# A change to a kernel

A Trainium2 kernel in Tile for eight cores. Each change is traced through the code before it is run; then its result is given, and at the end why.

## The inputs

From the reference program:

~~~python
kernel_name = 'mk_flamingo_gated_d2_seqx_r4_9e6c19'
~~~

The reference program's inputs, by name, type and shape, before any split over the cores:

~~~text
x: bfloat16 [4, 512, 256]
ctx_2048: bfloat16 [4, 512, 512]
g_xattn: bfloat16 [2]
g_ffn: bfloat16 [2]
L0_xattn_w_qkv: bfloat16 [768, 256]
L0_xattn_w_proj: bfloat16 [256, 256]
L0_xattn_b_proj: bfloat16 [256]
L0_ffn_Win: bfloat16 [256, 64]
L0_ffn_bin_: bfloat16 [64]
L0_ffn_W1: bfloat16 [64, 16]
L0_ffn_b1: bfloat16 [64, 16]
L0_ffn_W2: bfloat16 [64, 16]
L0_ffn_b2: bfloat16 [64]
L0_ffn_Wout: bfloat16 [64, 256]
L0_ffn_bout: bfloat16 [256]
L1_xattn_Wq: bfloat16 [256, 1024]
L1_xattn_Wkv: bfloat16 [512, 2048]
L1_xattn_null_kv: bfloat16 [2, 64]
L1_xattn_Wout: bfloat16 [1024, 256]
L1_xattn_ln_scale: bfloat16 [256]
L1_xattn_ln_bias: bfloat16 [256]
L1_ffn_Wg: bfloat16 [256, 8]
L1_ffn_bg: bfloat16 [8]
L1_ffn_W1: bfloat16 [8, 256, 1024]
L1_ffn_W2: bfloat16 [8, 1024, 256]
L1_ffn_W3: bfloat16 [8, 256, 1024]
~~~

## The kernel

This version passes the check below. Parts that the changes do not touch are left out, as marked.

~~~python
from contextlib import ExitStack
import concourse.bass as bass
import concourse.tile as tile
from concourse import mybir, masks
from concourse.dve_ops import TENSOR_MUL_SAT
BF = mybir.dt.bfloat16
F32 = mybir.dt.float32
FH = mybir.dt.float16
I32 = mybir.dt.int32
U32 = mybir.dt.uint32
ACT = mybir.ActivationFunctionType
ALU = mybir.AluOpType
AX = mybir.AxisListType
ET = mybir.EngineType
PAIR = ("core_a", "core_b")
Z_LO, Z_HI = 1e-20, 1e30
BFMAX = 3.3895313892515355e38
GROUPS = [(0, 7), (7, 14), (14, 16)]
FORCE = False
SAFE = True
def input_shard_spec():
    return {"x": (PAIR, None, None), "ctx_2048": (PAIR, None, None)}
def forward(tc, ins, mine, outer, psO, psM, safe, open_exchange=None):
    nc = tc.nc
    DT = BF if safe else FH
    es = ExitStack()
    cst = es.enter_context(tc.sbuf_pool(name="cst", bufs=1))
    wk = es.enter_context(tc.sbuf_pool(name="wk", bufs=1))
    sm = es.enter_context(tc.sbuf_pool(name="sm", bufs=4))
    att_cm = tc.sbuf_pool(name="att", bufs=1)
    at = att_cm.__enter__()
# ... lines 32 to 34 left out
    psS = psS_cm.__enter__()
    mm = nc.tensor.matmul
    pe, ac, dv, gp = nc.tensor, nc.scalar, nc.vector, nc.gpsimd
    region = ExitStack()
    region.enter_context(tc.manual_schedule(engines={ET.PE, ET.Activation, ET.Pool}))
    zw = cst.tile([128, 512], BF, name="zw")
    dv.memset(zw[:], 0.0)
    split = [False]
    flip = [0]
    def mtag(bulk=False):
        if split[0]:
            return "m1" if bulk else "m0"
        flip[0] ^= 1
        return f"m{flip[0]}"
    def warm(k):
        if safe:
            return
        pt = psM.tile([128, 512], F32, name="pwarm", tag=mtag())
        for _ in range(k):
            mm(pt[:], zw[:, 0:128], zw[:], start=True, stop=True, skip_group_check=True)
# ... lines 55 to 57 left out
    xin = cst.tile([128, 4, 256], BF, name="xin")
    ctx = ea.tile([128, 4, 512], BF, name="ctx")
    wqkv = ea.tile([128, 6, 256], BF, name="wqkv")
    wpr = ea.tile([128, 2, 256], BF, name="wpr")
    gg = cst.tile([128, 4], BF, name="gg")
# ... lines 63 to 66 left out
    ac.dma_start(out=wqkv[:, 0:2, :], in_=wsrc[:, 0:2, :])
    ac.dma_start(out=ctx[:, :, 0:256], in_=csrc[:, :, 0:256])
    nc.sync.dma_start(out=ctx[:, :, 256:512], in_=csrc[:, :, 256:512])
    nc.sync.dma_start(out=wqkv[:, 2:6, :], in_=wsrc[:, 2:6, :])
    zc1 = cst.tile([128, 1], F32, name="zc1")
    dv.memset(zc1[:], 0.0)
    junk = cst.tile([128, 1], F32, name="junk")
    ac.activation(junk[:], zc1[:], ACT.Exp)
    wkv = ea.tile([128, 4, 2048], BF, name="wkv")
# ... lines 76 to 80 left out
    def load(pool, name, shape, src, p0=None):
        t = pool.tile(shape, BF, name=name)
        nc.sync.dma_start(out=t[:], in_=src)
        return t
    win = load(cst, "win", [128, 2, 64], ins["L0_ffn_Win"].rearrange("(k p) m -> p k m", p=128))
    w1b = load(ea, "w1b", [64, 1024], ins["L0_ffn_W1"].rearrange("m h -> (m h)").partition_broadcast(64))
    w1k = cst.tile([65, 1024], BF, name="w1k")
# ... lines 88 to 107 left out
    vaug = at.tile([128, 8, 16, 17], BF, name="vaug")
    ident = cst.tile([128, 128], BF, name="ident")
    masks.make_identity(nc, ident[:])
    identh = cst.tile([128, 128], FH, name="identh")
    dv.tensor_copy(identh[:], ident[:])
    nhalf = cst.tile([128, 4], F32, name="nhalf")
    dv.memset(nhalf[:], -0.5)
    ones = cst.tile([128, 128], BF, name="ones")
    dv.memset(ones[:], 1.0)
    mask8 = cst.tile([128, 8], FH, name="mask8")
    mskt = cst.tile([128, 8], FH, name="mskt")
    gp.memset(mskt[:], 1.0)
    gp.affine_select(mskt[:], mskt[:], [[-16, 8]], ALU.is_ge, 0.0, base=0, channel_multiplier=1)
    gp.affine_select(mask8[:], mskt[:], [[16, 8]], ALU.is_ge, 0.0, base=15, channel_multiplier=-1)
    gp.memset(vaug[:, :, :, 16:17], 1.0)
    tg = cst.tile([128, 4], F32, name="tg")
    zall = cst.tile([128, 64], F32, name="zall")
    iof = cst.tile([128, 256], BF, name="iof")
    io8 = cst.tile([128, 8], F32, name="io8")
    ios = cst.tile([128, 2], F32, name="ios")
    onesh = cst.tile([128, 128], FH, name="onesh")
    ltrih = cst.tile([128, 128], FH, name="ltrih")
    rk0 = cst.tile([128, 256], BF, name="rk0")
    rk1 = cst.tile([128, 128], BF, name="rk1")
    def late_consts():
        gp.iota(iof[:], [[1, 256]], base=0, channel_multiplier=0, allow_small_or_imprecise_dtypes=True)
        gp.iota(io8[:], [[1, 8]], base=0, channel_multiplier=0, allow_small_or_imprecise_dtypes=True)
        gp.iota(ios[:], [[256, 2]], base=1, channel_multiplier=2, allow_small_or_imprecise_dtypes=True)
        gp.tensor_copy(onesh[:], ones[:])
        yield
        gp.affine_select(ltrih[:], onesh[:], [[1, 128]], ALU.is_gt, 0.0, base=0, channel_multiplier=-1)
        gp.tensor_tensor(rk1[:], ltrih[:], ltrih[:], ALU.add)
        gp.tensor_tensor(rk1[:], rk1[:], ident[:], ALU.add)
        yield
        gp.tensor_copy(rk0[:, 0:128], rk1[:])
        gp.tensor_scalar(rk0[:, 128:256], ones[:], 2.0, None, ALU.mult)
        yield
    def stats(src, eps):
        st = sm.tile([128, 6], F32, name="st")
        mv = sm.tile([128, 2], F32, name="mv")
        rs = sm.tile([128, 1], F32, name="rs")
        dv.bn_stats(st[:], src)
        dv.bn_aggr(mv[:], st[:])
        ve = sm.tile([128, 1], F32, name="ve")
        dv.tensor_scalar(ve[:], mv[:, 1:2], eps, None, ALU.add)
        gp.tensor_tensor(rs[:], ve[:], nhalf[:, 0:1], ALU.pow)
        return mv, rs
    def normalize(src, out, mvrs):
        mv, rs = mvrs
        dv.tensor_scalar(out, src, mv[:, 0:1], rs[:], ALU.subtract, ALU.mult)
    def transpose_to(dst_fn, srcs):
        dt = srcs[0].dtype
        pt = psM.tile([128, 8, 128], dt, name="pt", tag=mtag())
        for i, s in enumerate(srcs):
            pe.transpose(pt[:, i, :], s, (identh if dt == FH else ident)[:])
        dst_fn(pt[:, 0:len(srcs), :])
    wqT = ea.tile([128, 2, 512], BF, name="wqT")
    xn0 = ea.tile([128, 4, 256], FH, name="xn0")
    xnT = ea.tile([128, 2, 512], FH, name="xnT")
    ctxT = at.tile([128, 4, 512], BF, name="ctxT")
    qz = at.tile([128, 2, 4, 4, 128], DT, name="qz")
    kT = at.tile([128, 2, 512], DT, name="kT")
    wqT0 = ea.tile([128, 2, 256], BF, name="wqT0")
    q0 = [at.tile([128, 2, 128], DT, name=f"q0_{q}") for q in range(2)]
    def trans_wq():
        transpose_to(lambda p: ac.copy(wqT0[:], p.rearrange("p (k t) c -> p k (t c)", k=2)),
                     [wqkv[:, t, 128 * k:128 * k + 128] for k in range(2) for t in range(2)])
    def trans_wkv():
        transpose_to(lambda p: dv.tensor_copy(wqT[:], p.rearrange("p (k t) c -> p k (t c)", k=2)),
                     [wqkv[:, 2 + t, 128 * k:128 * k + 128] for k in range(2) for t in range(4)])
    def trans_ctx(c, eng):
        transpose_to(lambda p: eng(ctxT[:, c:c + 2, :], p.rearrange("p (c t) k -> p c (t k)", c=2)),
                     [ctx[:, t, 128 * (c + i):128 * (c + i) + 128] for i in range(2) for t in range(4)])
    def trans_x(tp):
        transpose_to(lambda p: dv.tensor_copy(xnT[:, :, 256 * tp:256 * tp + 256], p.rearrange("p (k t) q -> p k (t q)", k=2)),
                     [xn0[:, 2 * tp + t, 128 * k:128 * k + 128] for k in range(2) for t in range(2)])
    def q_proj(qt):
        pq = psM.tile([128, 2, 128], F32, name="pq", tag=mtag())
        for ft in range(2):
            for k in range(2):
                mm(pq[:, ft, :], wqT0[:, k, 128 * ft:128 * ft + 128], xnT[:, k, 128 * qt:128 * qt + 128], start=(k == 0), stop=(k == 1))
        dv.tensor_copy(q0[qt][:], pq[:])
    def q_mask(qt, f):
        g = f % 2
        return dv.tensor_tensor(qz[:, qt, f, :, :], q0[qt][:, f // 2, :].unsqueeze(1).to_broadcast([128, 4, 128]),
                                mask8[:, 4 * g:4 * g + 4].unsqueeze(2).to_broadcast([128, 4, 128]), ALU.mult)
# ... lines 194 to 206 left out
    wpT = cst.tile([128, 2, 256], BF, name="wpT")
    xb0 = cst.tile([128, 2, 256], BF, name="xb0")
    gsc = cst.tile([128, 256], F32, name="gsc")
    gbi = cst.tile([128, 256], F32, name="gbi")
    def prep_x():
# ... lines 212 to 219 left out
        for ft in range(2):
            pk = psM.tile([128, 512], F32, name="pk", tag=mtag())
# ... lines 222 to 225 left out
        for tp in range(2):
            pv = psM.tile([128, 2, 256], F32, name="pv", tag=mtag())
# ... lines 228 to 232 left out
    w2s = cst.tile([128, 8, 64], BF, name="w2s")
    bo = cst.tile([128, 256], F32, name="bo")
    sTf = cst.tile([65, 128], DT, name="sTf")
    dv.memset(sTf[64:65, :], 1.0)
    def prep_w():
# ... lines 238 to 248 left out
        w2t = ea.tile([128, 8, 64], BF, name="w2t")
# ... lines 250 to 256 left out
    k1T = at.tile([128, 8, 512], DT, name="k1T")
    v1 = at.tile([128, 4, 16, 65], DT, name="v1")
    wqn = cst.tile([128, 2, 16], DT, name="wqn")
    pns = {}
    nvx = cst.tile([16, 16, 65], BF, name="nvx")
    def kv1():
        gp.memset(v1[:, :, :, 64:65], 1.0)
        for b in range(2):
            for t in range(4 * b, 4 * b + 4):
                pk = psM.tile([128, 512], F32, name="pk", tag=mtag(True))
# ... lines 267 to 270 left out
            for kt in range(4):
                pk = psM.tile([128, 512], F32, name="pk", tag=mtag(True))
# ... lines 273 to 278 left out
    def nullprep():
        wqt = ea.tile([128, 2, 16, 64], DT, name="wqt")
# ... lines 281 to 289 left out
        nvt = ea.tile([16, 16, 65], BF, name="nvt")
# ... lines 291 to 296 left out
    if safe:
        idf = cst.tile([128, 128], F32, name="idf")
        dv.tensor_copy(idf[:], ident[:])
        selc = ea.tile([128, 4, 32], F32, name="selc")
# ... lines 301 to 303 left out
        selh = cst.tile([128, 16], F32, name="selh")
# ... lines 305 to 307 left out
        def neg_max_rows(mx, name):
            mp = cst.tile([128, 4, 32], F32, name="mp")
            dv.memset(mp[:], 0.0)
            for g in range(4):
                dv.tensor_scalar(mp[:, g, 0:16], mx, -1.0, None, ALU.mult)
            pm = psM.tile([128, 512], F32, name="pm", tag=mtag())
            mm(pm[:, 0:128], mp[:].rearrange("p a b -> p (a b)"), idf[:], start=True, stop=True)
            mT = cst.tile([128, 128], F32, name=name)
            dv.tensor_copy(mT[:], pm[:, 0:128])
            return mT
        def max0(qt):
            mx = cst.tile([128, 16], F32, name="mx0")
            for h in range(16):
                ft = h // 8
                S = psS.tile([128, 2, 512], F32, name="Sm", tag="s")
                q = qz[:, qt, h // 4, h % 4, :]
                mm(S[:, 0, :], q, ctxT[:, ft, :], start=True, stop=True)
                mm(S[:, 1, :], q, kT[:, ft, :], start=True, stop=True)
                dv.tensor_reduce(mx[:, h:h + 1], S[:].rearrange("p a b -> p (a b)"), AX.X, ALU.max)
            return neg_max_rows(mx[:], f"m0_{qt}")
        def max1(qt, q1):
            nl = cst.tile([128, 16], F32, name="nl")
            pn = psM.tile([128, 512], F32, name="pnm", tag=mtag())
            mm(pn[:, 0:16], pns[qt][:], idf[0:16, 0:16], start=True, stop=True)
            dv.tensor_copy(nl[:], pn[:, 0:16])
            mx = cst.tile([128, 16], F32, name="mx1")
            for t in range(8):
                for o in range(2):
                    S = psS.tile([128, 2, 512], F32, name="Sm", tag="s")
                    mm(S[:, 0, :], q1[:, t, o, :], k1T[:, t, :], start=True, stop=True)
                    dv.tensor_reduce(mx[:, 2 * t + o:2 * t + o + 1], S[:, 0, :], AX.X, ALU.max)
            dv.tensor_tensor(mx[:], mx[:], nl[:], ALU.max)
            return neg_max_rows(mx[:], f"m1_{qt}")
        M0, M1 = {}, {}
    OnL0 = {}
    OnL1 = {}
    q1s = {}
    def keys0(kt, ft):
        return ctxT[:, ft, 128 * kt:128 * kt + 128] if kt < 4 else kT[:, ft, 128 * (kt - 4):128 * (kt - 4) + 128]
    class Tile0:
        def __init__(s, qt, kp, f):
            s.qt, s.kp, s.f = qt, kp, f
        def scores(s):
            ft = s.f // 2
            s.S = psS.tile([128, 2, 512], F32, name="S", tag="s")
            for kk in range(2):
                mm(s.S[:, kk, :], keys0(2 * s.kp + kk, ft), qz[:, s.qt, s.f, :, :], start=True, stop=not safe, skip_group_check=safe)
                if safe:
                    for j in range(4):
                        h = 4 * s.f + j
                        mm(s.S[:, kk, 128 * j:128 * j + 128], selh[0:32, h:h + 1].to_broadcast([32, 128]), M0[s.qt][0:32, :],
                           start=False, stop=(j == 3), skip_group_check=True)
        def exp(s):
            s.P = at.tile([128, 2, 4, 128], BF, name="P", tag="P", bufs=3)
            ac.activation(s.P[:].rearrange("p a b c -> p (a b c)"), s.S[:].rearrange("p a b -> p (a b)"), ACT.Exp, scale=0.25)
        def av(s):
            qt, kp, f = s.qt, s.kp, s.f
            if kp == 0 and f == 0:
                O0[qt] = psO.tile([128, 16, 17], F32, name="O0", tag="o")
                mm(O0[qt][:].rearrange("p a b -> p (a b)"), zw[0:1, 0:128], zw[0:1, 0:272], start=True, stop=False, skip_group_check=True)
            O = O0[qt]
            for kk in range(2):
                for j in range(4):
                    mm(O[:, 4 * f + j, :], s.P[:, kk, j, :], vaug[:, 2 * kp + kk, 4 * f + j, :],
                       start=False, stop=(kp == 3 and f == 3 and kk == 1), skip_group_check=True)
            if kp == 3 and f == 3:
                zs = zall[:, 32 + 16 * qt:48 + 16 * qt]
                dv.tensor_copy(zs, O[:, :, 16])
                zc = sm.tile([128, 16], F32, name="zc")
                dv.reciprocal(zc[:], zs)
                OnL0[qt] = wk.tile([128, 16, 16], FH, name="On", bufs=2)
                dv.tensor_tensor(OnL0[qt][:], O[:, :, 0:16], zc[:].unsqueeze(2).to_broadcast([128, 16, 16]), ALU.mult)
    O0 = {}
    O1 = {}
    class Tile1:
        def __init__(s, qt, t):
            s.qt, s.t = qt, t
        def scores(s):
            q1 = q1s[s.qt]
            s.S = psS.tile([128, 4, 2, 128], F32, name="S1", tag="s")
            for kt in range(4):
                mm(s.S[:, kt, :, :], k1T[:, s.t, 128 * kt:128 * kt + 128], q1[:, s.t, :, :], start=True, stop=not safe, skip_group_check=safe)
                if safe:
                    for o in range(2):
                        h = 2 * s.t + o
                        mm(s.S[:, kt, o, :], selh[0:32, h:h + 1].to_broadcast([32, 128]), M1[s.qt][0:32, :],
                           start=False, stop=(o == 1), skip_group_check=True)
        def exp(s):
            if s.t == 0:
                pn = pns[s.qt]
                if safe:
                    pm = psM.tile([128, 512], F32, name="pnx", tag=mtag())
                    mm(pm[0:16, 0:128], idf[0:16, 0:16], pn[:], start=True, stop=False, skip_group_check=True)
                    mm(pm[0:16, 0:128], idf[0:16, 0:16], M1[s.qt][0:16, :], start=False, stop=True, skip_group_check=True)
                    pn = pm[0:16, 0:128]
                pnT[s.qt] = wk.tile([16, 128], BF, name="pnT")
                ac.activation(pnT[s.qt][:], pn if safe else pn[:], ACT.Exp, scale=0.125)
            s.P = at.tile([128, 4, 2, 128], BF, name="P1", tag="P", bufs=3)
            ac.activation(s.P[:].rearrange("p a b c -> p (a b c)"), s.S[:].rearrange("p a b c -> p (a b c)"), ACT.Exp, scale=0.125)
        def av(s):
            qt = s.qt
            s.open = (None, 0)
            if s.t == 0:
                OnL1[qt] = wk.tile([128, 16, 64], DT, name="On1")
            for o in range(2):
                h = 2 * s.t + o
                gi = [i for i, (a, b) in enumerate(GROUPS) if a <= h < b][0]
                a, b = GROUPS[gi]
                if h == a:
                    Ot = psO.tile([128, 512], F32, name="O1", tag="o")
                    O1[gi] = Ot
                    mm(Ot[:, 0:65 * (b - a)], pnT[qt][:], nvx[:, a:b, :], start=True, stop=False, skip_group_check=True)
                Ov = O1[gi][:, 0:65 * (b - a)].rearrange("p (h c) -> p h c", c=65)
                for kt in range(4):
                    mm(Ov[:, h - a, :], s.P[:, kt, o, :], v1[:, kt, h, :], start=False, stop=(h == b - 1 and kt == 3), skip_group_check=True)
                s.open = (gi, 65 * (b - a)) if h < b - 1 else (None, 0)
                if h == b - 1:
                    zs = zall[:, 16 * qt + a:16 * qt + b]
                    dv.tensor_copy(zs, Ov[:, :, 64])
                    zr = sm.tile([128, 7], F32, name="zr1")
                    dv.reciprocal(zr[:, 0:b - a], zs)
                    dv.tensor_tensor(OnL1[qt][:, a:b, :], Ov[:, :, 0:64], zr[:, 0:b - a].unsqueeze(2).to_broadcast([128, b - a, 64]), ALU.mult)
                    if gi < 2:
                        later(1, lambda gi=gi: out_transposes(qt, gi))
    pnT = {}
    OTs = {}
    BATCH = [(0, 3), (3, 7), (7, 8)]
    def out_transposes(qt, gi):
        if gi == 0:
            OTs[qt] = wk.tile([128, 8, 128], DT, name="OT")
        a, b = BATCH[gi]
        Onf = OnL1[qt][:].rearrange("p h d -> p (h d)")
        transpose_to(lambda p: dv.tensor_copy(OTs[qt][:, a:b, :], p), [Onf[:, 128 * k:128 * k + 128] for k in range(a, b)])
    x2bs = {}
    q1z = [at.tile([128, 8, 2, 128], DT, name=f"q1z{q}") for q in range(2)]
    for q in range(2):
        for o in range(2):
            gp.memset(q1z[q][64 - 64 * o:128 - 64 * o, :, o, :], 0.0)
    def mid(qt):
        O0T = wk.tile([128, 2, 128], FH, name="O0T")
        Of = OnL0[qt][:].rearrange("p h d -> p (h d)")
        transpose_to(lambda p: dv.tensor_copy(O0T[:], p), [Of[:, 0:128], Of[:, 128:256]])
        yield
        pp = psM.tile([128, 512], F32, name="pp", tag=mtag())
        for f in range(2):
            mm(pp[:, 0:256], O0T[:, f, :], wpT[:, f, :], start=(f == 0), stop=(f == 1))
        x1 = wk.tile([128, 256], F32, name="x1")
        dv.scalar_tensor_tensor(x1[:], pp[:, 0:256], tg[:, 0:1], xb0[:, qt, :], ALU.mult, ALU.add)
        sts = stats(x1[:], 1e-5)
        x1b = wk.tile([128, 256], F32, name="x1b")
        gp.tensor_tensor(x1b[:], x1[:], bo[:], ALU.add)
        xn = wk.tile([128, 256], FH, name="xn")
        normalize(x1[:], xn[:], sts)
# ... lines 461 to 464 left out
        xT = wk.tile([128, 2, 128], FH, name="xT")
        transpose_to(lambda p: dv.tensor_copy(xT[:], p), [xn[:, 0:128], xn[:, 128:256]])
        yield
        ps = psM.tile([128, 512], F32, name="ps", tag=mtag())
# ... lines 469 to 472 left out
        hT = wk.tile([128, 8, 128], DT, name="hT")
        for jg in range(2):
            ph = psM.tile([128, 4, 128], F32, name="ph", tag=mtag())
# ... lines 476 to 479 left out
        pg = psM.tile([128, 512], F32, name="pgf", tag=mtag())
        for j in range(8):
            mm(pg[0:64, 0:128], w2s[:, j, :], hT[:, j, :], start=(j == 0), stop=(j == 7))
        gT = wk.tile([64, 128], DT, name="gT")
        dv.tensor_scalar(gT[:], pg[0:64, 0:128], b2c[:], None, ALU.add)
        yield
        po = psM.tile([128, 512], F32, name="po", tag=mtag())
        mm(po[:, 0:256], gT[:], wo0[:], start=True, stop=True)
        x2 = wk.tile([128, 256], F32, name="x2")
        dv.scalar_tensor_tensor(x2[:], po[:, 0:256], tg[:, 2:3], x1b[:], ALU.mult, ALU.add)
        sts = stats(x2[:], 1e-5)
        x2bs[qt] = wk.tile([128, 256], F32, name="x2b", bufs=2)
        gp.tensor_tensor(x2bs[qt][:], x2[:], gbi[:], ALU.add)
        xn2 = wk.tile([128, 256], FH, name="xn2")
        normalize(x2[:], xn2[:], sts)
# ... lines 495 to 498 left out
        xT2 = wk.tile([128, 2, 128], FH, name="xT2")
        transpose_to(lambda p: dv.tensor_copy(xT2[:], p), [xn2[:, 0:128], xn2[:, 128:256]])
        yield
        q1 = q1z[qt]
        for t4 in range(2):
            pq = psM.tile([128, 4, 128], F32, name="pq1", tag=mtag())
            for t in range(4):
                for k in range(2):
                    mm(pq[:, t, :], wq1[:, k, 128 * (4 * t4 + t):128 * (4 * t4 + t) + 128], xT2[:, k, :], start=(k == 0), stop=(k == 1))
            for o in range(2):
                r = slice(64 * o, 64 * o + 64)
                (ac.copy if o else dv.tensor_copy)(q1[r, 4 * t4:4 * t4 + 4, o, :], pq[r])
            if t4 == 0:
                yield
        pn = psM.tile([128, 512], F32, name="pn", tag=mtag())
        for k in range(2):
            mm(pn[0:16, 0:128], wqn[:, k, :], xT2[:, k, :], start=(k == 0), stop=(k == 1))
        pns[qt] = wk.tile([16, 128], F32, name="pns", bufs=2)
        dv.tensor_copy(pns[qt][:], pn[0:16, 0:128])
        q1s[qt] = q1
        if safe:
            M1[qt] = max1(qt, q1)
        yield
    T = {}
    def tail(qt):
        pp = psM.tile([128, 512], F32, name="pp1", tag=mtag())
        for k in range(7):
            mm(pp[:, 0:256], OTs[qt][:, k, :], wo1[:, k, :], start=(k == 0), stop=False)
        out_transposes(qt, 2)
        mm(pp[:, 0:256], OTs[qt][:, 7, :], wo1[:, 7, :], start=False, stop=True)
        mv, rs = stats(pp[:, 0:256], 1e-6)
        a1 = wk.tile([128, 256], F32, name="a1")
        dv.scalar_tensor_tensor(a1[:], pp[:, 0:256], mv[:, 0:1], gsc[:], ALU.subtract, ALU.mult)
        x3 = wk.tile([128, 256], F32, name="x3")
        dv.scalar_tensor_tensor(x3[:], a1[:], rs[:], x2bs[qt][:], ALU.mult, ALU.add)
        yield
        X = wk.tile([128, 256], FH, name="X", bufs=2)
        normalize(x3[:], X[:], stats(x3[:], 1e-5))
        yield
        XT = wk.tile([128, 2, 128], FH, name="XT")
        transpose_to(lambda p: dv.tensor_copy(XT[:], p), [X[:, 0:128], X[:, 128:256]])
        x3b = wk.tile([128, 256], F32, name="x3b", bufs=2)
        yield
        pl = psM.tile([128, 512], F32, name="pl", tag=mtag())
        for k in range(2):
            mm(pl[:, 0:8], XT[:, k, :], wg[:, k, :], start=(k == 0), stop=(k == 1))
        lg = sm.tile([128, 8], F32, name="lg")
        dv.tensor_tensor(lg[:], pl[:, 0:8], bgb[:], ALU.add)
        mx = sm.tile([128, 8], F32, name="mx")
        ix = sm.tile([128, 8], U32, name="ix")
        dv.max_with_indices(mx[:], ix[:], lg[:])
        ixf = sm.tile([128, 2], F32, name="ixf")
        dv.tensor_copy(ixf[:], ix[:, 0:2])
        oh1 = sm.tile([128, 8], F32, name="oh1")
        dv.tensor_scalar(oh1[:], io8[:], ixf[:, 0:1], None, ALU.is_equal)
        oh2 = sm.tile([128, 8], F32, name="oh2")
        dv.tensor_scalar(oh2[:], io8[:], ixf[:, 1:2], None, ALU.is_equal)
        M = sm.tile([128, 8], BF, name="M")
        dv.tensor_tensor(M[:], oh1[:], oh2[:], ALU.add)
        dm = sm.tile([128, 1], F32, name="dm")
        dv.tensor_tensor(dm[:], mx[:, 0:1], mx[:, 1:2], ALU.subtract)
        th = sm.tile([128, 1], F32, name="th")
        ac.activation(th[:], dm[:], ACT.Tanh, scale=0.5)
        yield
        w1 = sm.tile([128, 1], F32, name="w1")
        dv.tensor_scalar(w1[:], th[:], 0.5, 0.5, ALU.mult, ALU.add)
        w2 = sm.tile([128, 1], F32, name="w2")
        dv.tensor_scalar(w2[:], th[:], -0.5, 0.5, ALU.mult, ALU.add)
        w8 = sm.tile([128, 8], F32, name="w8")
        dv.tensor_scalar(w8[:], oh1[:], w1[:], None, ALU.mult)
        dv.scalar_tensor_tensor(w8[:], oh2[:], w2[:], w8[:], ALU.mult, ALU.add)
        dv.scalar_tensor_tensor(x3b[:], X[:], tg[:, 3:4], x3[:], ALU.mult, ALU.add)
        T[qt] = (X, x3b, M, w8)
        yield
    def moe():
        mo = es.enter_context(tc.sbuf_pool(name="mo", bufs=1, reuse_waits="tile"))
        X, x3b, M, w8 = ([T[q][i] for q in range(2)] for i in range(4))
        gts = [mo.tile([128, 256], BF, name=f"g{i}") for i in range(5)]
        for t in gts:
            gp.memset(t[:], 0.0)
        split[0] = True
        pc = psM.tile([128, 512], F32, name="pc", tag=mtag(True))
        for t in range(2):
            mm(pc[0:1, 0:8], ones[:, 0:1], M[t][:], start=(t == 0), stop=(t == 1))
        pr = psM.tile([128, 512], F32, name="pr", tag=mtag())
        mm(pr[:, 0:8], ltrih[:], M[0][:], start=True, stop=True, skip_group_check=True)
        mm(pr[:, 8:16], ltrih[:], M[1][:], start=True, stop=False, skip_group_check=True)
        mm(pr[:, 8:16], ones[:], M[0][:], start=False, stop=True, skip_group_check=True)
        cn = sm.tile([1, 16], I32, name="cn")
        cf = sm.tile([1, 8], F32, name="cf")
        dv.tensor_scalar(cn[:, 0:8], pc[0:1, 0:8], 1.0, 256.0, ALU.max, ALU.min)
        dv.tensor_scalar(cf[:], pc[0:1, 0:8], 128.5, 255.0, ALU.is_gt, ALU.mult)
        dv.tensor_scalar(cn[:, 8:16], cf[:], 1.0, None, ALU.add)
        WHY = "clamped to 1..256 on the vector engine"
        def load_counts(ey, o):
            _, v = nc.values_load_multi_w_load_instructions(cn[0:1, o:o + 8], engines=(ey,), min_val=1, max_val=256,
                                                            skip_runtime_bounds_check_because=WHY)
            return v
        def set_shapes(eng, o, dims):
            for i in range(0, 8, 4):
                eng.move_shape([eng.shape_register(o + i + k) for k in range(4)], dims[i:i + 4])
        pos = sm.tile([128, 2, 8], F32, name="pos")
        sw = mo.tile([128, 2, 8, 256], BF, name="sw")
        for t in range(2):
            dv.scalar_tensor_tensor(pos[:, t, :], pr[:, 8 * t:8 * t + 8], 1.0, M[t][:], ALU.add, ALU.mult)
            dv.tensor_scalar(pos[:, t, :], pos[:, t, :], -1.0, None, ALU.add)
        def gather_matrix(e):
            for t in range(2):
                (dv if e < 2 else gp).tensor_scalar(sw[:, t, e, :], iof[:], pos[:, t, e:e + 1], w8[t][:, e:e + 1], ALU.is_equal, ALU.mult)
        gather_matrix(0)
        set_shapes(pe, 0, [[(1, v)] for v in load_counts(ET.PE, 0)])
        set_shapes(ac, 0, [[(1, v)] for v in load_counts(ET.Activation, 0)])
        set_shapes(dv, 8, [[(1, v)] for v in load_counts(ET.DVE, 0)])
        po = psM.tile([128, 2, 256], F32, name="pout", tag=mtag(True))
        mm(po[:].rearrange("p a b -> p (a b)"), zw[0:1, 0:128], zw[0:1, 0:512], start=True, stop=False, skip_group_check=True)
        xsr = [mo.tile([128, 2, 256], BF, name=f"xs{i}") for i in range(3)]
        pys, ys, sTs, codes = {}, {}, {}, {}
        def gather(e):
            rp, ra = pe.shape_register(e), ac.shape_register(e)
            pg = psM.tile([128, 2, 256], F32, name="pg", tag=mtag())
            for k in range(2):
                for t in range(2):
                    mm(pg[:, k, :].shape_from_register(rp), X[t][:, 128 * k:128 * k + 128], sw[:, t, e, :].shape_from_register(rp),
                       start=(k == 0 and t == 0), stop=(k == 1 and t == 1), skip_group_check=True)
            for k in range(2):
                ac.activation(xsr[e % 3][:, k, :].shape_from_register(ra), pg[:, k, :].shape_from_register(ra), ACT.Copy)
        def scatter_matrix(e):
            pp = psM.tile([128, 512], F32, name="pcode", tag=mtag())
            mm(pp[:, 0:256], M[0][:, e:e + 1].to_broadcast([128, 128]), rk0[:], start=True, stop=False, skip_group_check=True)
            mm(pp[:, 128:256], M[1][:, e:e + 1].to_broadcast([128, 128]), rk1[:], start=False, stop=True, skip_group_check=True)
            sTs[e] = mo.tile([128, 2, 256], BF, name="sT", bufs=3)
            codes[e] = pp
        def scatter_half(e, a):
            dv.tensor_scalar(sTs[e][:, a, :], codes[e][:, 0:256], ios[:, a:a + 1], None, ALU.is_equal)
        def hidden(u):
            e, j = divmod(u, 8)
            rp, ra, rd = pe.shape_register(e), ac.shape_register(e), dv.shape_register(8 + e)
            H = psS.tile([128, 2, 256], F32, name="H", tag="h")
            for a, W in enumerate((W1, W3)):
                for k in range(2):
                    mm(H[:, a, :].shape_from_register(rp), W[e][:, k, 128 * j:128 * j + 128], xsr[e % 3][:, k, :].shape_from_register(rp),
                       start=(a == 0 and k == 0), stop=(a == 1 and k == 1), skip_group_check=True)
            s1 = mo.tile([128, 256], BF, name="s1", bufs=4)
            ac.activation(s1[:].shape_from_register(ra), H[:, 0, :].shape_from_register(ra), ACT.Silu)
            dv.custom_op(TENSOR_MUL_SAT, out=gts[u % 5][:].shape_from_register(rd), in0=s1[:].shape_from_register(rd), in1=H[:, 1, :].shape_from_register(rd), s0=BFMAX, s1=-BFMAX)
        def down(u):
            e, j = divmod(u, 8)
            if j == 0:
                pys[e] = psO.tile([128, 2, 256], F32, name="py", tag="o")
# ... lines 648 to 650 left out
            mm(py[:, 1, :].shape_from_register(r2), g[:, 128:256], w.shape_from_register(r2),
               start=False, stop=(j == 7), skip_group_check=True)
            if j == 7:
                ys[e] = mo.tile([128, 2, 256], BF, name="y", bufs=2)
                ac.copy(ys[e][:, 0, :], py[:, 0, :])
                ra2 = ac.shape_register(8 + e)
                ac.activation(ys[e][:, 1, :].shape_from_register(ra2), py[:, 1, :].shape_from_register(ra2), ACT.Copy)
        def scatter(e):
            r2 = pe.shape_register(8 + e)
            for a in range(2):
                for t in range(2):
                    o, r = po[:, t, :], ys[e][:, a, :]
                    if a == 1:
                        o, r = (v.shape_from_register(r2) for v in (o, r))
                    mm(o, sTs[e][:, a, 128 * t:128 * t + 128], r, start=False, stop=(e == 7 and a == 1 and t == 1), skip_group_check=True)
        gather_matrix(1)
        gather(0)
        LAG = 3
        for u in range(64 + LAG):
            e, j = divmod(u, 8)
            if u < 64:
                hidden(u)
                if u == 1:
                    set_shapes(pe, 8, [[(1, v)] for v in load_counts(ET.PE, 8)])
                    set_shapes(ac, 8, [[(1, v)] for v in load_counts(ET.Activation, 8)])
                if j == 0 and e < 6:
                    gather_matrix(e + 2)
            if u >= LAG:
                down(u - LAG)
# ... lines 680 to 685 left out
                    scatter_half(e, (j - 4) // 2)
                if j == 6 and e > 0:
                    scatter(e - 1)
        scatter(7)
        for t in range(2):
            res = mo.tile([128, 256], BF, name="res") if safe else mine[:, t, :]
            dv.scalar_tensor_tensor(res[:] if safe else res, po[:, t, :], tg[:, 3:4], x3b[t][:], ALU.mult, ALU.add)
            if safe:
                ac.copy(mine[:, t, :], res[:])
    due = []
    step = [0]
    def later(k, fn):
        due.append((step[0] + k, fn))
    def drain(g):
        for _ in g:
            pass
    def advance(g, k=1):
        for _ in range(k):
            next(g, None)
# ... lines 705 to 707 left out
    tiles = [Tile0(q, kp, f) for q in range(2) for kp in range(4) for f in range(4)] + [Tile1(q, t) for q in range(2) for t in range(8)]
    n = len(tiles)
    def open_late():
        early_cm.__exit__(None, None, None)
        la = es.enter_context(tc.sbuf_pool(name="late", bufs=1, side="right", reuse_waits="tile"))
        for e in range(8):
            if e >= 4:
                W3.append(load(la, f"mw3_{e}", [128, 2, 1024], ins["L1_ffn_W3"][e].rearrange("(k p) h -> p k h", p=128)))
            W2.append(load(la, f"mw2_{e}", [128, 8, 256], ins["L1_ffn_W2"][e].rearrange("(k p) d -> p k d", p=128)))
    if open_exchange is not None:
        starts_exchange = 20
    else:
        starts_exchange = None
    if safe:
        drain(gx)
        M0[0] = max0(0)
        advance(gw, 2)
# ... lines 725 to 730 left out
    for i in range(n):
        step[0] = i
        cur[0] = starts.get(i, cur[0])
        if i == 36:
            drain(gk)
            drain(gn)
            open_late()
            split[0] = False
        tiles[i].exp()
        need = {32: gm[0], 40: gm[1]}.get(i + 2)
        if need is not None:
            tiles[i].av()
            drain(need)
            tiles[i + 2].scores()
        else:
            if i + 2 < n:
                tiles[i + 2].scores()
# ... lines 748 to 755 left out
        elif i == 3:
            advance(cur[0])
            ac.activation(tg[:], gg[:], ACT.Tanh)
        else:
            advance(cur[0])
        if i > 8:
# ... lines 762 to 769 left out
        if i == 16:
            drain(gw)
        if i == starts_exchange:
            open_exchange()
    for d in due:
        d[1]()
    ac.activation(junk[:], zc1[:], ACT.Silu)
    drain(gt[0])
    next(gt[1])
    ptw = psS.tile([128, 512], F32, name="ptw", tag="s")
    for _ in range(8):
        mm(ptw[:], zw[:, 0:128], zw[:], start=True, stop=True, skip_group_check=True)
    drain(gt[1])
    ptw = psS.tile([128, 512], F32, name="ptw", tag="s")
    for _ in range(4):
        mm(ptw[:], zw[:, 0:128], zw[:], start=True, stop=True, skip_group_check=True)
    flag = None
    if not safe:
        zk = cst.tile([128, 64], F32, name="zk")
        gp_ok = cst.tile([128, 64], F32, name="zok")
        gp.tensor_scalar(zk[:], zall[:], Z_LO, None, ALU.is_ge)
        gp.tensor_scalar(gp_ok[:], zall[:], Z_HI, None, ALU.is_le)
        gp.tensor_tensor(zk[:], zk[:], gp_ok[:], ALU.mult)
        zm = cst.tile([128, 1], BF, name="zm")
        dv.tensor_reduce(zm[:], zk[:], AX.X, ALU.min)
        pf = psM.tile([128, 512], F32, name="pf", tag=mtag())
        mm(pf[0:1, 0:1], zm[:], ones[:, 0:1], start=True, stop=True)
        flag = outer.tile([1, 1], I32, name="flag")
        dv.tensor_scalar(flag[:], pf[0:1, 0:1], 1e9 if FORCE else 127.5, None, ALU.is_lt)
    att_cm.__exit__(None, None, None)
    psS_cm.__exit__(None, None, None)
    psS = es.enter_context(tc.psum_pool(name="psH", bufs=4))
    region.close()
    with tc.manual_schedule(engines={ET.PE, ET.Activation, ET.DVE}):
        moe()
    es.close()
    return flag
def kernel(tc, ins, outs):
    nc = tc.nc
    ins = {k: v[tuple([slice(None)] * len(v.shape))] for k, v in ins.items()}
    out = outs[0][:, :, :]
    with (tc.sbuf_pool(name="outer", bufs=1) as outer,
          tc.psum_pool(name="psO", bufs=2) as psO, tc.psum_pool(name="psM", bufs=1) as psM, ExitStack() as ex):
        mine = outer.tile([128, 2, 256], BF, name="mine")
        every = outer.tile([128, 8, 2, 256], BF, name="every")
        ov = out.rearrange("b (h t p) d -> p (b h) t d", h=2, p=128)
        box = []
        def open_exchange():
            box.append(ex.enter_context(tc.collective(replica_groups=[list(range(8))], shared_outs=[every[:]], sems=2)))
        flag = forward(tc, ins, mine, outer, psO, psM, False, open_exchange)
        if SAFE:
            fv = nc.values_load(flag[0:1, 0:1], min_val=0, max_val=1)
            with tc.If(fv == 1):
                forward(tc, ins, mine, outer, psO, psM, True)
        (cc,) = box
        for t in range(2):
# ... lines 826 to 830 left out
~~~

## The check

Each version is built for the chip and then run in the instruction-level simulator with its race detector on. The run must end, and the outputs must be finite and agree with the reference within bounds. A version can fail by a data race, a semaphore race, a deadlock, NaN or inf, wrong values, a read of memory that it has not written, or a refusal by the build. The simulator fills memory that was never written with NaN and refuses most reads of bytes that still belong to an earlier tile. Tile gives a tile its slot at its first write; tiles of one tag take their slots in the order in which the code first writes them, while other ready work may be reordered; a deadlock over slots is found when the kernel is built.

## Change 1, to the kernel above

~~~diff
--- before.py
+++ after.py
@@ -122,16 +122,14 @@
     gp.memset(vaug[:, :, :, 16:17], 1.0)
     tg = cst.tile([128, 4], F32, name="tg")
     zall = cst.tile([128, 64], F32, name="zall")
-    iof = cst.tile([128, 256], BF, name="iof")
-    io8 = cst.tile([128, 8], F32, name="io8")
+    iof = cst.tile([128, 256], FH, name="iof")
     ios = cst.tile([128, 2], F32, name="ios")
     onesh = cst.tile([128, 128], FH, name="onesh")
     ltrih = cst.tile([128, 128], FH, name="ltrih")
     rk0 = cst.tile([128, 256], BF, name="rk0")
     rk1 = cst.tile([128, 128], BF, name="rk1")
     def late_consts():
-        gp.iota(iof[:], [[1, 256]], base=0, channel_multiplier=0, allow_small_or_imprecise_dtypes=True)
-        gp.iota(io8[:], [[1, 8]], base=0, channel_multiplier=0, allow_small_or_imprecise_dtypes=True)
+        gp.iota(iof[:], [[1, 256]], base=1, channel_multiplier=0, allow_small_or_imprecise_dtypes=True)
         gp.iota(ios[:], [[256, 2]], base=1, channel_multiplier=2, allow_small_or_imprecise_dtypes=True)
         gp.tensor_copy(onesh[:], ones[:])
         yield
@@ -334,7 +332,7 @@
             for t in range(8):
                 for o in range(2):
                     S = psS.tile([128, 2, 512], F32, name="Sm", tag="s")
-                    mm(S[:, 0, :], q1[:, t, o, :], k1T[:, t, :], start=True, stop=True)
+                    mm(S[:, 0, :], q1[t // 2][:, t % 2, o, :], k1T[:, t, :], start=True, stop=True)
                     dv.tensor_reduce(mx[:, 2 * t + o:2 * t + o + 1], S[:, 0, :], AX.X, ALU.max)
             dv.tensor_tensor(mx[:], mx[:], nl[:], ALU.max)
             return neg_max_rows(mx[:], f"m1_{qt}")
@@ -386,7 +384,7 @@
             q1 = q1s[s.qt]
             s.S = psS.tile([128, 4, 2, 128], F32, name="S1", tag="s")
             for kt in range(4):
-                mm(s.S[:, kt, :, :], k1T[:, s.t, 128 * kt:128 * kt + 128], q1[:, s.t, :, :], start=True, stop=not safe, skip_group_check=safe)
+                mm(s.S[:, kt, :, :], k1T[:, s.t, 128 * kt:128 * kt + 128], q1[s.t // 2][:, s.t % 2, :, :], start=True, stop=not safe, skip_group_check=safe)
                 if safe:
                     for o in range(2):
                         h = 2 * s.t + o
@@ -439,10 +437,11 @@
         Onf = OnL1[qt][:].rearrange("p h d -> p (h d)")
         transpose_to(lambda p: dv.tensor_copy(OTs[qt][:, a:b, :], p), [Onf[:, 128 * k:128 * k + 128] for k in range(a, b)])
     x2bs = {}
-    q1z = [at.tile([128, 8, 2, 128], DT, name=f"q1z{q}") for q in range(2)]
+    q1z = [[at.tile([128, 2, 2, 128], DT, name=f"q1z{q}_{t}") for t in range(4)] for q in range(2)]
     for q in range(2):
-        for o in range(2):
-            gp.memset(q1z[q][64 - 64 * o:128 - 64 * o, :, o, :], 0.0)
+        for t in range(4):
+            for o in range(2):
+                gp.memset(q1z[q][t][64 - 64 * o:128 - 64 * o, :, o, :], 0.0)
     def mid(qt):
         O0T = wk.tile([128, 2, 128], FH, name="O0T")
         Of = OnL0[qt][:].rearrange("p h d -> p (h d)")
@@ -500,26 +499,32 @@
         transpose_to(lambda p: dv.tensor_copy(xT2[:], p), [xn2[:, 0:128], xn2[:, 128:256]])
         yield
         q1 = q1z[qt]
+        pn = psM.tile([128, 512], F32, name="pn", tag=mtag())
+        for k in range(2):
+            mm(pn[0:16, 0:128], wqn[:, k, :], xT2[:, k, :], start=(k == 0), stop=(k == 1))
+        pns[qt] = wk.tile([16, 128], F32, name="pns", bufs=2)
+        q1s[qt] = q1
         for t4 in range(2):
             pq = psM.tile([128, 4, 128], F32, name="pq1", tag=mtag())
             for t in range(4):
                 for k in range(2):
                     mm(pq[:, t, :], wq1[:, k, 128 * (4 * t4 + t):128 * (4 * t4 + t) + 128], xT2[:, k, :], start=(k == 0), stop=(k == 1))
-            for o in range(2):
-                r = slice(64 * o, 64 * o + 64)
-                (ac.copy if o else dv.tensor_copy)(q1[r, 4 * t4:4 * t4 + 4, o, :], pq[r])
+            for t2 in range(2):
+                for o in range(2):
+                    rr = slice(64 * o, 64 * o + 64)
+                    (ac.copy if o else dv.tensor_copy)(q1[2 * t4 + t2][rr, :, o, :], pq[rr, 2 * t2:2 * t2 + 2, :])
             if t4 == 0:
+                dv.tensor_copy(pns[qt][:], pn[0:16, 0:128])
                 yield
-        pn = psM.tile([128, 512], F32, name="pn", tag=mtag())
-        for k in range(2):
-            mm(pn[0:16, 0:128], wqn[:, k, :], xT2[:, k, :], start=(k == 0), stop=(k == 1))
-        pns[qt] = wk.tile([16, 128], F32, name="pns", bufs=2)
-        dv.tensor_copy(pns[qt][:], pn[0:16, 0:128])
-        q1s[qt] = q1
         if safe:
             M1[qt] = max1(qt, q1)
         yield
     T = {}
+    last_w8 = []
+    Mall = cst.tile([128, 2, 8], BF, name="Mall")
+    w8all = cst.tile([128, 2, 8], F32, name="w8all")
+    tops = cst.tile([128, 8], F32, name="tops")
+    dv.memset(tops[:], 3.3e38)
     def tail(qt):
         pp = psM.tile([128, 512], F32, name="pp1", tag=mtag())
         for k in range(7):
@@ -529,7 +534,7 @@
         mv, rs = stats(pp[:, 0:256], 1e-6)
         a1 = wk.tile([128, 256], F32, name="a1")
         dv.scalar_tensor_tensor(a1[:], pp[:, 0:256], mv[:, 0:1], gsc[:], ALU.subtract, ALU.mult)
-        x3 = wk.tile([128, 256], F32, name="x3")
+        x3 = wk.tile([128, 256], F32, name="x3", bufs=2)
         dv.scalar_tensor_tensor(x3[:], a1[:], rs[:], x2bs[qt][:], ALU.mult, ALU.add)
         yield
         X = wk.tile([128, 256], FH, name="X", bufs=2)
@@ -545,45 +550,37 @@
         lg = sm.tile([128, 8], F32, name="lg")
         dv.tensor_tensor(lg[:], pl[:, 0:8], bgb[:], ALU.add)
         mx = sm.tile([128, 8], F32, name="mx")
-        ix = sm.tile([128, 8], U32, name="ix")
-        dv.max_with_indices(mx[:], ix[:], lg[:])
-        ixf = sm.tile([128, 2], F32, name="ixf")
-        dv.tensor_copy(ixf[:], ix[:, 0:2])
-        oh1 = sm.tile([128, 8], F32, name="oh1")
-        dv.tensor_scalar(oh1[:], io8[:], ixf[:, 0:1], None, ALU.is_equal)
-        oh2 = sm.tile([128, 8], F32, name="oh2")
-        dv.tensor_scalar(oh2[:], io8[:], ixf[:, 1:2], None, ALU.is_equal)
-        M = sm.tile([128, 8], BF, name="M")
-        dv.tensor_tensor(M[:], oh1[:], oh2[:], ALU.add)
-        dm = sm.tile([128, 1], F32, name="dm")
-        dv.tensor_tensor(dm[:], mx[:, 0:1], mx[:, 1:2], ALU.subtract)
-        th = sm.tile([128, 1], F32, name="th")
-        ac.activation(th[:], dm[:], ACT.Tanh, scale=0.5)
-        yield
-        w1 = sm.tile([128, 1], F32, name="w1")
-        dv.tensor_scalar(w1[:], th[:], 0.5, 0.5, ALU.mult, ALU.add)
-        w2 = sm.tile([128, 1], F32, name="w2")
-        dv.tensor_scalar(w2[:], th[:], -0.5, 0.5, ALU.mult, ALU.add)
-        w8 = sm.tile([128, 8], F32, name="w8")
-        dv.tensor_scalar(w8[:], oh1[:], w1[:], None, ALU.mult)
-        dv.scalar_tensor_tensor(w8[:], oh2[:], w2[:], w8[:], ALU.mult, ALU.add)
-        dv.scalar_tensor_tensor(x3b[:], X[:], tg[:, 3:4], x3[:], ALU.mult, ALU.add)
-        T[qt] = (X, x3b, M, w8)
+        dv.max(mx[:], lg[:])
+        m2 = sm.tile([128, 8], F32, name="m2")
+        dv.tensor_copy(tops[:, 0:2], mx[:, 0:2])
+        dv.match_replace(m2[:], tops[:], lg[:], -BFMAX)
+        M, w8 = Mall[:, qt, :], w8all[:, qt, :]
+        dv.tensor_tensor(M, m2[:], lg[:], ALU.not_equal)
+        ms = sm.tile([128, 1], F32, name="ms")
+        dv.tensor_scalar(ms[:], mx[:, 0:1], mx[:, 1:2], -0.5, ALU.add, ALU.mult)
+        th = sm.tile([128, 8], F32, name="th")
+        ac.activation(th[:], lg[:], ACT.Tanh, bias=ms[:])
+        T[qt] = (X, x3, x3b)
+        yield
+        dv.tensor_scalar(th[:], th[:], 0.5, 0.5, ALU.mult, ALU.add)
+        last_w8[:] = [dv.tensor_tensor(w8, th[:], M, ALU.mult)]
         yield
     def moe():
         mo = es.enter_context(tc.sbuf_pool(name="mo", bufs=1, reuse_waits="tile"))
-        X, x3b, M, w8 = ([T[q][i] for q in range(2)] for i in range(4))
+        X, x3, x3b = ([T[q][i] for q in range(2)] for i in range(3))
+        M = [Mall[:, q, :] for q in range(2)]
+        sw = mo.tile([128, 2, 8, 256], BF, name="sw")
         gts = [mo.tile([128, 256], BF, name=f"g{i}") for i in range(5)]
         for t in gts:
             gp.memset(t[:], 0.0)
         split[0] = True
         pc = psM.tile([128, 512], F32, name="pc", tag=mtag(True))
         for t in range(2):
-            mm(pc[0:1, 0:8], ones[:, 0:1], M[t][:], start=(t == 0), stop=(t == 1))
+            mm(pc[0:1, 0:8], ones[:, 0:1], M[t], start=(t == 0), stop=(t == 1))
         pr = psM.tile([128, 512], F32, name="pr", tag=mtag())
-        mm(pr[:, 0:8], ltrih[:], M[0][:], start=True, stop=True, skip_group_check=True)
-        mm(pr[:, 8:16], ltrih[:], M[1][:], start=True, stop=False, skip_group_check=True)
-        mm(pr[:, 8:16], ones[:], M[0][:], start=False, stop=True, skip_group_check=True)
+        mm(pr[:, 0:8], ltrih[:], M[0], start=True, stop=True, skip_group_check=True)
+        mm(pr[:, 8:16], ltrih[:], M[1], start=True, stop=False, skip_group_check=True)
+        mm(pr[:, 8:16], ones[:], M[0], start=False, stop=True, skip_group_check=True)
         cn = sm.tile([1, 16], I32, name="cn")
         cf = sm.tile([1, 8], F32, name="cf")
         dv.tensor_scalar(cn[:, 0:8], pc[0:1, 0:8], 1.0, 256.0, ALU.max, ALU.min)
@@ -598,19 +595,16 @@
             for i in range(0, 8, 4):
                 eng.move_shape([eng.shape_register(o + i + k) for k in range(4)], dims[i:i + 4])
         pos = sm.tile([128, 2, 8], F32, name="pos")
-        sw = mo.tile([128, 2, 8, 256], BF, name="sw")
-        for t in range(2):
-            dv.scalar_tensor_tensor(pos[:, t, :], pr[:, 8 * t:8 * t + 8], 1.0, M[t][:], ALU.add, ALU.mult)
-            dv.tensor_scalar(pos[:, t, :], pos[:, t, :], -1.0, None, ALU.add)
+        dv.scalar_tensor_tensor(pos[:], pr[:, 0:16].rearrange("p (t e) -> p t e", t=2), 1.0, Mall[:], ALU.add, ALU.mult)
         def gather_matrix(e):
+            rd = dv.shape_register(8 + e)
             for t in range(2):
-                (dv if e < 2 else gp).tensor_scalar(sw[:, t, e, :], iof[:], pos[:, t, e:e + 1], w8[t][:, e:e + 1], ALU.is_equal, ALU.mult)
-        gather_matrix(0)
+                dv.tensor_scalar(sw[:, t, e, :].shape_from_register(rd), iof[:].shape_from_register(rd), pos[:, t, e:e + 1], w8all[:, t, e:e + 1], ALU.is_equal, ALU.mult)
+        set_shapes(dv, 8, [[(1, v)] for v in load_counts(ET.DVE, 0)])
         set_shapes(pe, 0, [[(1, v)] for v in load_counts(ET.PE, 0)])
         set_shapes(ac, 0, [[(1, v)] for v in load_counts(ET.Activation, 0)])
-        set_shapes(dv, 8, [[(1, v)] for v in load_counts(ET.DVE, 0)])
+        gather_matrix(0)
         po = psM.tile([128, 2, 256], F32, name="pout", tag=mtag(True))
-        mm(po[:].rearrange("p a b -> p (a b)"), zw[0:1, 0:128], zw[0:1, 0:512], start=True, stop=False, skip_group_check=True)
         xsr = [mo.tile([128, 2, 256], BF, name=f"xs{i}") for i in range(3)]
         pys, ys, sTs, codes = {}, {}, {}, {}
         def gather(e):
@@ -673,6 +667,12 @@
                 if u == 1:
                     set_shapes(pe, 8, [[(1, v)] for v in load_counts(ET.PE, 8)])
                     set_shapes(ac, 8, [[(1, v)] for v in load_counts(ET.Activation, 8)])
+                if u == 2:
+                    mm(po[:].rearrange("p a b -> p (a b)"), zw[0:1, 0:128], zw[0:1, 0:512], start=True, stop=False, skip_group_check=True)
+                if u == 4:
+                    check()
+                if u in (5, 6):
+                    dv.scalar_tensor_tensor(x3b[u - 5][:], X[u - 5][:], tg[:, 3:4], x3[u - 5][:], ALU.mult, ALU.add)
                 if j == 0 and e < 6:
                     gather_matrix(e + 2)
             if u >= LAG:
@@ -740,7 +740,10 @@
         need = {32: gm[0], 40: gm[1]}.get(i + 2)
         if need is not None:
             tiles[i].av()
-            drain(need)
+            wt = psS.tile([128, 512], F32, name="wt", tag="s")
+            for _ in need:
+                for _ in range(0 if safe else 2):
+                    mm(wt[:], zw[:, 0:128], zw[:], start=True, stop=True, skip_group_check=True)
             tiles[i + 2].scores()
         else:
             if i + 2 < n:
@@ -783,19 +786,22 @@
     ptw = psS.tile([128, 512], F32, name="ptw", tag="s")
     for _ in range(4):
         mm(ptw[:], zw[:, 0:128], zw[:], start=True, stop=True, skip_group_check=True)
-    flag = None
-    if not safe:
-        zk = cst.tile([128, 64], F32, name="zk")
-        gp_ok = cst.tile([128, 64], F32, name="zok")
-        gp.tensor_scalar(zk[:], zall[:], Z_LO, None, ALU.is_ge)
-        gp.tensor_scalar(gp_ok[:], zall[:], Z_HI, None, ALU.is_le)
-        gp.tensor_tensor(zk[:], zk[:], gp_ok[:], ALU.mult)
+    flag = None if safe else outer.tile([1, 1], I32, name="flag")
+    def check():
+        if safe:
+            return
         zm = cst.tile([128, 1], BF, name="zm")
         dv.tensor_reduce(zm[:], zk[:], AX.X, ALU.min)
         pf = psM.tile([128, 512], F32, name="pf", tag=mtag())
         mm(pf[0:1, 0:1], zm[:], ones[:, 0:1], start=True, stop=True)
-        flag = outer.tile([1, 1], I32, name="flag")
         dv.tensor_scalar(flag[:], pf[0:1, 0:1], 1e9 if FORCE else 127.5, None, ALU.is_lt)
+    if not safe:
+        zk = cst.tile([128, 64], F32, name="zk")
+        zok = cst.tile([128, 64], F32, name="zok")
+        with tc.issue_after(last_w8[0].ins):
+            gp.tensor_scalar(zk[:], zall[:], Z_LO, None, ALU.is_ge)
+            gp.tensor_scalar(zok[:], zall[:], Z_HI, None, ALU.is_le)
+            gp.tensor_tensor(zk[:], zk[:], zok[:], ALU.mult)
     att_cm.__exit__(None, None, None)
     psS_cm.__exit__(None, None, None)
     psS = es.enter_context(tc.psum_pool(name="psH", bufs=4))
~~~

### Trace

1. Hunks, in order.
 - `iof` becomes FH with base 1. `io8` goes.
 - `max1` and `Tile1.scores` index a list of four `[128, 2, 2, 128]` tiles in place of one `[128, 8, 2, 128]` tile.
 - `q1z` and its memsets are split the same way.
 - `mid`: the `pn` matmuls, `pns` and `q1s` move ahead of the `pq1` loop, and the copies are split.
 - New cst tiles: `Mall`, `w8all`, `tops`.
 - `tail`: `x3` gets two buffers. Routing becomes max, match_replace and one 8-wide Tanh. `x3b` is no longer written there.
 - `moe`: `pos` is 1-based. `gather_matrix` is all on DVE with shape registers. The `po` zeroing moves to u == 2, `check()` to u == 4, and `x3b` to u 5 and 6.
 - Main loop: a `wt` tile of tag "s" around `need`.
 - End of `forward`: the flag test is split into Pool work and `check()`.

2. Are the gather positions still right? `pos = (pr + 1) * M`: the k-th selected token (from 0) gets k + 1, an unselected one 0. `iof` holds 1..256, all exact in fp16. Position 1 matches column 0, position 256 matches column 255, and 0 matches nothing. The removed `-1.0` and the new base cancel. `pr[:, 0:16]` viewed as t, e agrees with the matmul columns 0:8 and 8:16. It is the instruction's only PSUM tensor input, which the Trainium skill's PSUM page allows.

3. Does `sw` have unwritten columns that are read? `sw[:, t, e, :].shape_from_register(rd)` writes n columns, where `rd = dv.shape_register(8 + e)` was set by `set_shapes(dv, 8, ... load_counts(ET.DVE, 0))`, so n is `cn[e]`. `gather` reads with `pe.shape_register(e)`, set from `load_counts(ET.PE, 0)`, the same `cn[e]`. Width written equals width read. The DVE registers are set before `gather_matrix(0)` in the code, and DVE is manually ordered in `moe`. A count of 0 is clamped to 1: column 0 is written with zeros and read. For e = 0..5 the call `if j == 0 and e < 6: gather_matrix(e + 2)` runs during expert e, ahead of the gather for e + 2. `gts` is zeroed once, at the start of `moe`, as before. Closed.

4. Routing. `dv.max` puts the top eight, sorted, into `mx`. `tops[:, 0:2]` receives the best two; columns 2..7 stay 3.3e38 from the memset, which matches no logit. `match_replace` puts -BFMAX where the two were, so `not_equal` gives 1 in exactly two columns. -BFMAX is finite in fp32. `ms = (m0 + m1) * -0.5`, so `tanh(lg + ms)` is tanh((m0-m1)/2) at the first and its negative at the second. Then 0.5·t + 0.5 gives the old `w1` and `w2`, and `M` zeroes the other six. Values agree. A tie at the top has both equal values in `tops`, so two columns should be replaced. The Trainium skill does not spell out tie handling.

5. Is `tops` shared unsafely by the two tails? Tail 1's copy into `tops[:, 0:2]` must follow tail 0's match_replace. Both are DVE accesses to one tile, so the tracked write-after-read orders them. `Mall` and `w8all` are written per `qt` in disjoint slices and read in `moe` after both drains: `drain(gt[0])`, `drain(gt[1])`.

6. `x3`, `X` and `x3b` live on into `moe`. `x3` has bufs=2, two tails write one each, and `wk` is closed only by `es.close()`. `x3b[0]` and `x3b[1]` are written at u = 5 and 6 and first read in the final `res` loop. Written before read.

7. `q1z` indexing. For t4 = 1, t2 = 0 the copy takes `pq[rr, 0:2, :]`, heads-pairs t = 4, 5, into tile 2·1 + 0 = 2. The reader at t = 5 takes `q1[2][:, 1]`. For t = 7: tile 3, index 1. The memsets clear the half of the partitions that `rr` does not fill, per o. Every byte is written before the scores.

8. `mid`: can `pn` and `pq1` block each other on a psM slot? With `flip` they take different tags; the second `pq1` returns to `pn`'s tag, after `dv.tensor_copy(pns[qt][:], pn...)` in the t4 == 0 trip. If `split[0]` is set while `mid(0)` runs (the setting lines are left out), both are "m0". Then the first `pq1` matmul waits for `pn`'s release, which needs the `pns` copy written later in the code. That copy depends only on `pn`'s matmuls, and DVE is not among `engines={ET.PE, ET.Activation, ET.Pool}`, so it may go ahead of the q1 copies. No cycle.

9. `wt` and the "s" slots, taking two (the pool line is left out). At i = 30, S30 has been read by exp(30) and S31 is live. If `need` still has steps left, `wt` takes S30's slot. S32 then takes `wt`'s slot after its writes, or S31's, freed by exp(31). On ACT exp(31) follows only `mid`'s ACT copies, whose matmuls precede S32 on PE, so S32 proceeds. S33 takes the other slot. At i = 38 the same holds. In the safe pass the inner range is 0, so `wt` is never written and never takes a slot.

10. `po` zeroing at u == 2: m1 goes `pc` then `po`. The first `scatter(0)` is at e = 1, j = 6, so u = 14. PE order is manual; the start=True precedes every accumulation.

11. `check()` at u == 4: `pf` takes m0, the single slot that `pr`, `pg` and `pcode` share. Could it fall between `scatter_matrix(0)` and `scatter_half(0, 1)`? DVE is manual, so the flag's tensor_scalar would then sit ahead of the scatter_half that must free `pcode`, a cycle. `check()` stands before the `down` call and the scatter section of the same trip. If `scatter_matrix(e)` is at j == 4 or later, `pf` comes and goes first; if at j ≤ 3, it deadlocks. Lines 680 to 685 decide and are left out; `(j - 4) // 2` gives the earliest first half as j = 4, which permits a code matrix in that trip. Not shown as a failure.

12. Flag data: `zk` is made on Pool from a fully written `zall` (columns 0..31 by Tile1, 32..63 by Tile0). `issue_after(last_w8[0].ins)` names a DVE instruction while the block traces Pool ones, so it adds no edge that could close a cycle. `flag` is in `outer`, written at u == 4, and loaded after `forward` returns. In the safe pass `check` returns at once.

13. Space: `x3` adds 1 KiB, the new constants about 128 bytes, and several `sm` tiles of four buffers vanish. Growth is small.

14. Weighing. No printed line gives wrong values, an unwritten read or an unordered access. The riskiest new access is `pf` in m0 at u == 4; its place before the scatter section of its trip keeps it clear unless an unseen line starts `pcode` earlier. The second is `pn` against `pq1`, closed by DVE's free order. The forecast is a pass, with a slot deadlock as the main alternative.

Verdict before the run: it passes the check (chance of passing: 71 in 100).

### Result

The version deadlocked.

~~~text
concourse.bass_interp.DeadlockException: Deadlock detected!
Tile pf_1929 (needed by I-1930, InstMatmult from kernel.py::796) is waiting for a slot of tag 'm0' of pool 'psM' (bufs=1); all of that tag's slots are held by pcode_1915.
If the tiles on a line above must be live at the same time, raise bufs= for their tag or give some of them another tag.
Core 0, ins I-1931, InstTensorScalarPtr from kernel.py::797 deadlocked waiting for instruction I-1930, InstMatmult from kernel.py::796 to complete in instruction I-1931
Core 0, ins I-1932, InstMatmult from kernel.py::644 deadlocked waiting for instruction I-1930, InstMatmult from kernel.py::796 to start in instruction I-1932
Core 0, ins I-1933, InstMatmult from kernel.py::645 deadlocked waiting for instruction I-1932, InstMatmult from kernel.py::644 to start in instruction I-1933
Core 0, ins I-1934, InstTensorScalarPtr from kernel.py::626 deadlocked waiting for instruction I-1931, InstTensorScalarPtr from kernel.py::797 to start in instruction I-1934
Core 0, ins I-1936, InstMatmult from kernel.py::633 deadlocked waiting for instruction I-1933, InstMatmult from kernel.py::645 to start in instruction I-1936
Core 0, ins I-1937, InstMatmult from kernel.py::633 deadlocked waiting for instruction I-1936, InstMatmult from kernel.py::633 to start in instruction I-1937
Core 0, ins I-1938, InstMatmult from kernel.py::633 deadlocked waiting for instruction I-1937, InstMatmult from kernel.py::633 to start in instruction I-1938
Core 0, ins I-1941, InstActivation from kernel.py::636 deadlocked waiting for instruction I-1937, Ins
~~~

## Trying a fix

Step 11's second branch holds. pcode_1915 holds the one m0 slot, so pf_1929's matmul I-1930 waits; flag write I-1931 keeps scatter_half I-1934 behind it on DVE. Eight numbers for `hidden(4)` before `zm` place pcode at the end of trip 3. `check()` can precede it. The message is cut.

~~~diff
--- before.py
+++ after.py
@@ -670,5 +670,5 @@
                 if u == 2:
                     mm(po[:].rearrange("p a b -> p (a b)"), zw[0:1, 0:128], zw[0:1, 0:512], start=True, stop=False, skip_group_check=True)
-                if u == 4:
+                if u == 3:
                     check()
                 if u in (5, 6):
~~~

At u == 3, `check()` stands ahead of `down(0)` and the section that likely starts `pcode`. `pf` takes m0 after `pr` and `pg`, whose readers come earlier, and its flag write frees it before `pcode`. The `zk` work on Pool depends only on finished sums. No tile or byte is added. The remaining risk is a fault the deadlock hid, such as in the tie handling, the `wt` slots or `issue_after`; it weighs modestly. Chance of passing: 84 in 100.

The patched version passed the check.

The run confirms that `check()` at u == 3 cures the fault for the check; the patched version was not run on a chip. The fix rests on left-out lines: that `pcode` starts at the end of trip 3 is read from instruction numbers and fits the pass, but no printed line shows it. The reduction and the flag test now stand one trip earlier in the DVE order. The change is otherwise kept, and its other hunks were not tested alone.

## Why change 1 failed

In a one-slot tag under a manual order, no reader of the tile that holds the slot may stand, in its own engine's order, behind the next tile's first write or behind anything that waits for that write. Here `scatter_half` stood behind the flag write on DVE, and the flag write waited for the matmul into `pf`. The rule comes from `split[0] = True`, which sends `mtag()` to "m0", and from `manual_schedule` over PE, Activation and DVE. Before the change the flag test stood ahead of `moe()`, so `pf` came and went before `moe` wrote any code matrix.

On a chip. The build stops while the instructions are being ordered, so no program exists and nothing reaches a chip.

The trace in hindsight. Step 11 found the right place and the right mechanism, and both of its branches hold. It then set the open case aside as "Not shown as a failure", and step 14 leaned on the safe branch: "its place before the scatter section of its trip keeps it clear unless an unseen line starts `pcode` earlier".

That the code matrix is not written before j = 4 was only a guess. The printed code did not settle it; the message does. `(j - 4) // 2` dates the first half, not the matrix, which has to precede it and may stand in an earlier trip. An m0 tile whose reader is a later DVE instruction in a manual order was reason enough to put deadlock first.

Step 8 allowed DVE to run ahead in `mid`, which is a different region and does not apply in `moe`. The passing run shows no second fault behind this one.

To carry over. When a new tile joins a one-slot tag inside a manually ordered region, list every tile of that tag and check that no reader of the one before it stands, in its own engine's order, behind the new tile's first write or anything that waits for that write. Check the new tile's readers against the next tile of the tag in the same way. A reader on another engine may be written after that first write, as long as neither it nor anything ahead of it on its engine waits for the write or for work behind the write.
